# A change to a kernel

A Trainium2 kernel in Tile for eight cores. Each change is traced through the code before it is run; then its result is given, and at the end why.

## The inputs

From the reference program:

~~~python
kernel_name = 'mk_seq_preln_d1_jaxref_r4_b929b8'
~~~

The reference program's inputs, by name, type and shape, before any split over the cores:

~~~text
L0_attn_x: bfloat16 [4, 2048, 256]
L0_attn_W_in: bfloat16 [1024, 256]
L0_attn_conv_w: bfloat16 [512, 1, 4]
L0_attn_conv_b: bfloat16 [512]
L0_attn_W_x: bfloat16 [33, 512]
L0_attn_W_dt: bfloat16 [512, 1]
L0_attn_b_dt: bfloat16 [512]
L0_attn_A_log: bfloat16 [16]
L0_attn_D: bfloat16 [512]
L0_attn_W_out: bfloat16 [256, 512]
L0_ffn_w1_w: bfloat16 [1024, 256]
L0_ffn_w1_s: bfloat16 [1024]
L0_ffn_w2_w: bfloat16 [1024, 256]
L0_ffn_w2_s: bfloat16 [1024]
L0_ffn_h1_w: bfloat16 [1024, 1024]
L0_ffn_h1_s: bfloat16 [1024]
L0_ffn_h2_w: bfloat16 [1024, 1024]
L0_ffn_h2_s: bfloat16 [1024]
L0_ffn_w3_w: bfloat16 [256, 1024]
L0_ffn_w3_s: bfloat16 [256]
~~~

## The kernel

This version passes the check below. Lines that stand in the diff are not repeated here, as marked.

~~~python
import concourse.bass as bass
import concourse.tile as tile
from concourse import mybir
from concourse.masks import make_identity
BF = mybir.dt.bfloat16
# ... lines 6 to 16 stand in the diff
        "L0_ffn_w1_w": (eight, None),
        "L0_ffn_w1_s": (eight,),
        "L0_ffn_w2_w": (eight, None),
        "L0_ffn_w2_s": (eight,),
        "L0_ffn_h1_w": (eight, None),
        "L0_ffn_h1_s": (eight,),
        "L0_ffn_h2_w": (eight, None),
        "L0_ffn_h2_s": (eight,),
        "L0_ffn_w3_w": (eight, None),
        "L0_ffn_w3_s": (eight,),
        "L0_attn_W_out": (eight, None),
        "L0_attn_W_dt": ("hbm", None),
        "L0_attn_b_dt": ("hbm",),
        "L0_attn_D": ("hbm",),
    }
def kernel(tc, ins, outs):
    nc = tc.nc
    out = outs[0]
    x = ins["L0_attn_x"]
    pid = nc.partition_id()
    half = pid % 2
    batch = pid // 2
    with (
# ... lines 40 to 52 stand in the diff
        oth = 256 - half * 256
        for i, off in enumerate((own, oth, 512 + half * 256)):
            nc.sync.dma_start(
                out=wn[:, 2 * i : 2 * i + 2, :],
                in_=w_in[bass.ds(off, 256), :].rearrange("(k p) c -> p k c", p=128),
            )
        wx = cp.tile([33, 4, 128], BF, name="wx")
# ... lines 60 to 96 stand in the diff
            nc.tensor.transpose(pt[:, j, :33], wx[:, j, :], ident[:33, :33])
        nc.vector.tensor_copy(wxT[:], pt[:, :, :33])
        cwf = cp.tile([128, 4, 4], F32, name="cwf")
        nc.vector.tensor_copy(cwf[:], cw[:])
        cbf = cp.tile([128, 4], F32, name="cbf")
        nc.vector.tensor_copy(cbf[:], cb[:])
        bdtf = cp.tile([128, 2], F32, name="bdtf")
        nc.vector.tensor_copy(bdtf[:], bdt[:])
        dskf = cp.tile([128, 2], F32, name="dskf")
        nc.vector.tensor_copy(dskf[:], dsk[:])
# ... lines 107 to 365 stand in the diff
~~~

## The check

Each version is built for the chip and then run in the instruction-level simulator with its race detector on. The run must end, and the outputs must be finite and agree with the reference within bounds. A version can fail by a data race, a semaphore race, a deadlock, NaN or inf, wrong values, a read of memory that it has not written, or a refusal by the build. The simulator fills memory that was never written with NaN and refuses most reads of bytes that still belong to an earlier tile. Tile gives a tile its slot at its first write; tiles of one tag take their slots in the order in which the code first writes them, while other ready work may be reordered; a deadlock over slots is found when the kernel is built.

## Change 1, to the kernel above

~~~diff
--- before.py
+++ after.py
@@ -6,11 +6,11 @@
 F32 = mybir.dt.float32
 ALU = mybir.AluOpType
 ACTF = mybir.ActivationFunctionType
+ENG = mybir.EngineType
 CORES = [list(range(8))]
-SEQ = 2048
-T = 512
-NCH = SEQ // T
-TS = T // 8
+CHUNKS = (256, 512, 512, 512, 256)
+TM = max(CHUNKS)
+STARTS = tuple(sum(CHUNKS[:i]) for i in range(len(CHUNKS)))
 def input_shard_spec():
     eight = ("core_a", "core_b", "hbm")
     return {
@@ -40,13 +40,24 @@
         tc.sbuf_pool(name="const", bufs=1) as cp,
         tc.sbuf_pool(name="work", bufs=2) as wp,
         tc.sbuf_pool(name="scan", bufs=2) as sp,
-        tc.psum_pool(name="pmisc", bufs=3) as pm,
+        tc.psum_pool(name="pmisc", bufs=5) as pm,
         tc.psum_pool(name="py", bufs=1) as py,
-        tc.psum_pool(name="pf", bufs=3) as pf,
         tc.tile_pool(name="dram", bufs=2, space=bass.MemoryType.DRAM) as dp,
     ):
+        xts = {}
+        def load_x(c):
+            T, t0 = CHUNKS[c], STARTS[c]
+            xt = wp.tile([128, TM // 128, 256], BF, name="xt", tag="xt")
+            nc.sync.dma_start(
+                out=xt[:, : T // 128, :],
+                in_=x[bass.ds(batch, 1), t0 : t0 + T, :].rearrange("o (j p) d -> p (o j) d", p=128),
+            )
+            xts[c] = xt
+        load_x(0)
         ident = cp.tile([128, 128], BF, name="ident")
         make_identity(nc, ident[:])
+        mhalf = cp.tile([128, 4], F32, name="mhalf")
+        nc.vector.memset(mhalf[:], -0.5)
         wn = cp.tile([128, 6, 256], BF, name="wn")
         w_in = ins["L0_attn_W_in"]
         own = half * 256
@@ -60,37 +71,37 @@
         cw = cp.tile([128, 4, 4], BF, name="cw")
         cb = cp.tile([128, 4], BF, name="cb")
         for i, off in enumerate((own, oth)):
-            nc.sync.dma_start(
-                out=wx[:, 2 * i : 2 * i + 2, :],
-                in_=ins["L0_attn_W_x"][:, bass.ds(off, 256)].rearrange("r (k p) -> r k p", p=128),
-            )
-            nc.scalar.dma_start(
+            nc.gpsimd.dma_start(
                 out=cw[:, 2 * i : 2 * i + 2, :],
                 in_=ins["L0_attn_conv_w"][bass.ds(off, 256), :, :].rearrange("(k p) o t -> p k (o t)", p=128),
             )
             nc.scalar.dma_start(
+                out=wx[:, 2 * i : 2 * i + 2, :],
+                in_=ins["L0_attn_W_x"][:, bass.ds(off, 256)].rearrange("r (k p) -> r k p", p=128),
+            )
+            nc.gpsimd.dma_start(
                 out=cb[:, 2 * i : 2 * i + 2],
                 in_=ins["L0_attn_conv_b"][bass.ds(off, 256)].rearrange("(k p) -> p k", p=128),
             )
-        bdt = cp.tile([128, 2], BF, name="bdt")
-        nc.scalar.dma_start(out=bdt[:], in_=ins["L0_attn_b_dt"][:].rearrange("(k p) -> p k", p=128))
-        dsk = cp.tile([128, 2], BF, name="dsk")
-        nc.scalar.dma_start(out=dsk[:], in_=ins["L0_attn_D"][:].rearrange("(k p) -> p k", p=128))
         wdt = cp.tile([33, 256], BF, name="wdt")
         nc.vector.memset(wdt[:], 0.0)
         nc.scalar.dma_start(out=wdt[32:33, :], in_=ins["L0_attn_W_dt"][:, :].rearrange("e o -> o e"))
+        bdt = cp.tile([128, 2], BF, name="bdt")
+        nc.scalar.dma_start(out=bdt[:], in_=ins["L0_attn_b_dt"][:].rearrange("(k p) -> p k", p=128))
         alog = cp.tile([128, 16], BF, name="alog")
         nc.scalar.dma_start(out=alog[:], in_=ins["L0_attn_A_log"][:].unsqueeze(0).to_broadcast([128, 16]))
+        dsk = cp.tile([128, 2], BF, name="dsk")
+        nc.gpsimd.dma_start(out=dsk[:], in_=ins["L0_attn_D"][:].rearrange("(k p) -> p k", p=128))
         aneg = cp.tile([128, 16], F32, name="aneg")
         nc.scalar.activation(aneg[:], alog[:], ACTF.Exp)
         nc.vector.tensor_scalar_mul(aneg[:], aneg[:], -1.0)
         winT = cp.tile([128, 2, 6, 128], BF, name="winT")
-        for k in range(2):
-            for g in range(2):
+        for g in range(2):
+            for k in range(2):
                 pt = pm.tile([128, 3, 128], BF, name="pt", tag="m")
                 for j in range(3):
                     nc.tensor.transpose(pt[:, j, :], wn[:, 3 * g + j, 128 * k : 128 * k + 128], ident[:])
-                nc.vector.tensor_copy(winT[:, k, 3 * g : 3 * g + 3, :], pt[:])
+                nc.scalar.copy(winT[:, k, 3 * g : 3 * g + 3, :], pt[:])
         wxT = cp.tile([128, 4, 33], BF, name="wxT")
         pt = pm.tile([128, 4, 64], BF, name="pt", tag="m")
         for j in range(4):
@@ -107,259 +118,497 @@
         cdiag = cp.tile([128, 4, 4, 128], BF, name="cdiag")
         for e in range(4):
             for k in range(4):
-                nc.gpsimd.tensor_scalar_mul(cdiag[:, e, k, :], ident[:], cwf[:, e, k : k + 1])
+                nc.vector.tensor_scalar_mul(cdiag[:, e, k, :], ident[:], cwf[:, e, k : k + 1])
         ddiag = cp.tile([128, 2, 128], BF, name="ddiag")
         for e in range(2):
-            nc.gpsimd.tensor_scalar_mul(ddiag[:, e, :], ident[:], dskf[:, e : e + 1])
+            nc.vector.tensor_scalar_mul(ddiag[:, e, :], ident[:], dskf[:, e : e + 1])
+        state = cp.tile([128, 2, 16], F32, name="state")
+        nc.vector.memset(state[:], 0.0)
         NW1, NH, NW3, NWO = 256, 1024, 256, 128
         o_w1, o_w2, o_wo = 0, NW1, 2 * NW1
         o_h1 = 2 * NW1 + NWO
         o_h2 = o_h1 + NH
         o_w3 = o_h2 + NH
         NTOT = o_w3 + NW3
-        wmine = wp.tile([128, NTOT], BF, name="wmine", tag="oall", bufs=1)
         wall = cp.tile([128, 8, NTOT], BF, name="wall")
-        for nm, sn, rows, cols, off in (
-            ("w1_w", "w1_s", 128, 256, o_w1),
-            ("w2_w", "w2_s", 128, 256, o_w2),
-            ("W_out", None, 32, 512, o_wo),
-            ("h1_w", "h1_s", 128, 1024, o_h1),
-            ("h2_w", "h2_s", 128, 1024, o_h2),
-            ("w3_w", "w3_s", 32, 1024, o_w3),
-        ):
-            pre = "L0_ffn_" if sn else "L0_attn_"
-            wnat = wp.tile([128, 1024], BF, name="wnat", tag="wnat")
-            nc.sync.dma_start(out=wnat[:rows, :cols], in_=ins[pre + nm][:, :])
-            if sn:
-                sc = wp.tile([128, 1], BF, name="sc", tag="sc")
-                nc.scalar.dma_start(out=sc[:rows, :], in_=ins[pre + sn][:].unsqueeze(1))
-                scf = wp.tile([128, 1], F32, name="scf", tag="scf")
-                nc.vector.tensor_copy(scf[:rows, :], sc[:rows, :])
-                nc.vector.tensor_scalar_mul(wnat[:rows, :cols], wnat[:rows, :cols], scf[:rows, :])
-            nb = cols // 128
-            for b0 in range(0, nb, 4):
-                n = min(4, nb - b0)
-                pt = pm.tile([128, n, rows], BF, name="pt", tag="m")
+        def weights():
+            wmine = wp.tile([128, NTOT], BF, name="wmine", tag="oall", bufs=1)
+            loads = []
+            for q, (nm, sn, rows, cols, off) in enumerate(
+                (
+                    ("w1_w", "w1_s", 128, 256, o_w1),
+                    ("w2_w", "w2_s", 128, 256, o_w2),
+                    ("W_out", None, 32, 512, o_wo),
+                    ("h1_w", "h1_s", 128, 1024, o_h1),
+                    ("h2_w", "h2_s", 128, 1024, o_h2),
+                    ("w3_w", "w3_s", 32, 1024, o_w3),
+                )
+            ):
+                pre = "L0_ffn_" if sn else "L0_attn_"
+                wnat = wp.tile([128, 1024], BF, name="wnat", tag=("yall", "yc", "wnat")[q % 3], bufs=1)
+                nc.sync.dma_start(out=wnat[:rows, :cols], in_=ins[pre + nm][:, :])
+                sc = None
+                if sn:
+                    sc = wp.tile([128, 1], BF, name="sc", tag="sc", bufs=5)
+                    nc.sync.dma_start(out=sc[:rows, :], in_=ins[pre + sn][:].unsqueeze(1))
+                loads.append((wnat, sc, rows, cols, off))
+                if q == 2 or q == 5:
+                    yield
+                    for wnat, sc, rows, cols, off in loads:
+                        if sc is not None:
+                            scf = wp.tile([128, 1], F32, name="scf", tag="scf")
+                            nc.vector.tensor_copy(scf[:rows, :], sc[:rows, :])
+                            nc.vector.tensor_scalar_mul(wnat[:rows, :cols], wnat[:rows, :cols], scf[:rows, :])
+                        nb = cols // 128
+                        pt = pm.tile([128, nb, rows], BF, name="pt", tag="m")
+                        for j in range(nb):
+                            nc.tensor.transpose(
+                                pt[:, j, :], wnat[:rows, 128 * j : 128 * j + 128], ident[:rows, :rows]
+                            )
+                        nc.scalar.copy(
+                            wmine[:, off : off + nb * rows].rearrange("p (j r) -> p j r", r=rows), pt[:]
+                        )
+                        yield
+                    loads = []
+            with tc.collective(replica_groups=CORES, shared_outs=[wall[:]], sems=1) as cc:
+                (recv,) = cc.sems
+                cc.remote_dma_broadcast_einops(wall[:], wmine[:], remote_sem=recv, repeat="R p f -> S p R f")
+                cc.wait_inc(recv, 16, acquire=[wall[:]])
+        def ln_stats(src):
+            n = len(src)
+            st = wp.tile([128, 4, 6], F32, name="lnst", tag="lnst")
+            mv = wp.tile([128, 4, 2], F32, name="lnmv", tag="lnmv")
+            rs = wp.tile([128, 4, 1], F32, name="lnrs", tag="lnrs")
+            p = src[0].shape[0]
+            for j in range(n):
+                nc.vector.bn_stats(st[:p, j, :], src[j])
+            for j in range(n):
+                nc.vector.bn_aggr(mv[:p, j, :], st[:p, j, :])
+            nc.vector.tensor_scalar_add(rs[:p, :n, :], mv[:p, :n, 1:2], 1e-5)
+            nc.gpsimd.tensor_tensor(rs[:p, :n, :], rs[:p, :n, :], mhalf[:p, :n].unsqueeze(2), ALU.pow)
+            return mv, rs
+        def ln_norm(src, dst, st):
+            mv, rs = st
+            p = src[0].shape[0]
+            for j in range(len(src)):
+                nc.vector.tensor_scalar(dst[j], src[j], mv[:p, j, 0:1], rs[:p, j, :], ALU.subtract, ALU.mult)
+        halo = cp.tile([128, 4, 4], BF, name="halo")
+        class A:
+            def __init__(self, c):
+                self.c, self.T = c, CHUNKS[c]
+            def stats(self):
+                n = self.T // 128
+                xt = xts.pop(self.c)
+                self.src = [xt[:, j, :] for j in range(n)]
+                self.st = ln_stats(self.src)
+            def norm(self):
+                T, n = self.T, self.T // 128
+                xn = wp.tile([128, TM // 128, 256], BF, name="xn", tag="xn", bufs=1)
+                ln_norm(self.src, [xn[:, j, :] for j in range(n)], self.st)
+                self.xnT = wp.tile([128, 2, TM], BF, name="xnT", tag="xnT")
+                pt = pm.tile([128, 2, TM], BF, name="pt", tag="m")
                 for j in range(n):
-                    nc.tensor.transpose(
-                        pt[:, j, :], wnat[:rows, 128 * (b0 + j) : 128 * (b0 + j) + 128], ident[:rows, :rows]
-                    )
-                nc.any.tensor_copy(
-                    wmine[:, off + b0 * rows : off + (b0 + n) * rows].rearrange("p (j r) -> p j r", r=rows), pt[:]
-                )
-        with tc.collective(replica_groups=CORES, shared_outs=[wall[:]], sems=1) as cc:
-            (recv,) = cc.sems
-            cc.remote_dma_broadcast_einops(wall[:], wmine[:], remote_sem=recv, repeat="R p f -> S p R f")
-            cc.wait_inc(recv, 16, acquire=[wall[:]])
-        xres = cp.tile([128, NCH, 2, 256], BF, name="xres")
-        for c in range(NCH):
-            for b in range(4):
-                nc.scalar.dma_start(
-                    out=xres[64 * (b % 2) : 64 * (b % 2) + 64, c, b // 2, :],
-                    in_=x[b, bass.ds(c * T + pid * TS, TS), :],
-                )
-        state = cp.tile([128, 2, 16], F32, name="state")
-        nc.vector.memset(state[:], 0.0)
-        mhalf = cp.tile([128, 4], F32, name="mhalf")
-        nc.vector.memset(mhalf[:], -0.5)
-        def layernorm(src, dst, n):
-            st = wp.tile([128, n, 6], F32, name="lnst", tag=f"lnst{n}")
-            mv = wp.tile([128, n, 2], F32, name="lnmv", tag=f"lnmv{n}")
-            rs = wp.tile([128, n, 1], F32, name="lnrs", tag=f"lnrs{n}")
-            for j in range(n):
-                nc.vector.bn_stats(st[:, j, :], src[j])
-                nc.vector.bn_aggr(mv[:, j, :], st[:, j, :])
-            nc.vector.tensor_scalar_add(rs[:], mv[:, :, 1:2], 1e-5)
-            nc.gpsimd.tensor_tensor(rs[:], rs[:], mhalf[:, :n].unsqueeze(2), ALU.pow)
-            for j in range(n):
-                nc.vector.tensor_scalar(dst[j], src[j], mv[:, j, 0:1], rs[:, j, :], ALU.subtract, ALU.mult)
-        prev_xpad = [None]
-        def stage_a(c):
-            xt = wp.tile([128, 4, 256], BF, name="xt", tag="xt")
-            nc.sync.dma_start(
-                out=xt[:],
-                in_=x[bass.ds(batch, 1), c * T : (c + 1) * T, :].rearrange("o (j p) d -> p (o j) d", p=128),
-            )
-            xn = wp.tile([128, 4, 256], BF, name="xn", tag="xn")
-            layernorm([xt[:, j, :] for j in range(4)], [xn[:, j, :] for j in range(4)], 4)
-            xnT = wp.tile([128, 2, T], BF, name="xnT", tag="xnT")
-            pt = pm.tile([128, 2, T], BF, name="pt", tag="m")
-            for j in range(4):
-                for k in range(2):
-                    nc.tensor.transpose(
-                        pt[:, k, 128 * j : 128 * j + 128], xn[:, j, 128 * k : 128 * k + 128], ident[:]
-                    )
-            nc.scalar.copy(xnT[:], pt[:])
-            xpad = wp.tile([128, 4, T + 4], BF, name="xpad", tag="xpad")
-            if c == 0:
-                nc.vector.memset(xpad[:, :, 0:4], 0.0)
-            else:
-                nc.gpsimd.tensor_copy(xpad[:, :, 0:4], prev_xpad[0][:, :, T : T + 4])
-            prev_xpad[0] = xpad
-            xc = wp.tile([128, 4, T], BF, name="xc", tag="xc")
-            for e in range(4):
-                pp = pm.tile([128, T], F32, name="pp", tag="m")
-                for k in range(2):
-                    nc.tensor.matmul(pp[:], lhsT=winT[:, k, e, :], rhs=xnT[:, k, :], start=k == 0, stop=k == 1)
-                nc.scalar.copy(xpad[:, e, 4 : T + 4], pp[:])
-            for e in range(4):
-                pp = pm.tile([128, T], F32, name="pp", tag="m")
-                for k in range(4):
-                    nc.tensor.matmul(
-                        pp[:], lhsT=cdiag[:, e, k, :], rhs=xpad[:, e, k + 1 : k + 1 + T], start=k == 0, stop=k == 3
-                    )
-                nc.scalar.activation(xc[:, e, :], pp[:], ACTF.Silu, bias=cbf[:, e : e + 1])
-            ps = pm.tile([33, T], F32, name="ps", tag="m")
-            for e in range(4):
-                nc.tensor.matmul(ps[:], lhsT=wxT[:, e, :], rhs=xc[:, e, :], start=e == 0, stop=e == 3)
-            ssm = wp.tile([33, T], BF, name="ssm", tag="ssm")
-            nc.vector.tensor_copy(ssm[:], ps[:])
-            bcd = dp.tile([32, T], BF, name="bcd", tag="bcd")
-            nc.sync.dma_start(out=bcd[:, :], in_=ssm[0:32, :])
-            bc = wp.tile([128, 32, T], BF, name="bc", tag="bc", bufs=1)
-            for q in range(4):
-                nc.sync.dma_start(
-                    out=bc[:, 8 * q : 8 * q + 8, :],
-                    in_=bcd[8 * q : 8 * q + 8, :].unsqueeze(0).to_broadcast([128, 8, T]),
-                )
-            dt = wp.tile([128, 2, T], BF, name="dt", tag="dt")
-            dtx = wp.tile([128, 2, T], BF, name="dtx", tag="dtx")
-            for e in range(2):
-                pp = pm.tile([128, T], F32, name="pp", tag="m")
-                nc.tensor.matmul(pp[:], lhsT=wdt[:, 128 * e : 128 * e + 128], rhs=ssm[:], start=True, stop=True)
-                nc.scalar.activation(dt[:, e, :], pp[:], ACTF.Softplus, bias=bdtf[:, e : e + 1])
-            nc.vector.tensor_tensor(dtx[:], dt[:], xc[:, 0:2, :], ALU.mult)
-            return xnT, xc, bc, dt, dtx
-        def stage_s(c, st):
-            xnT, xc, bc, dt, dtx = st
-            yy = wp.tile([128, 8, 2, TS], BF, name="yy", tag="yy")
-            for e in range(2):
-                yp = py.tile([128, T], F32, name="yp", tag=f"yp{e}")
-                for k in range(2):
-                    nc.tensor.matmul(yp[:], lhsT=winT[:, k, 4 + e, :], rhs=xnT[:, k, :], start=k == 0, stop=False)
-                nc.tensor.matmul(yp[:], lhsT=ddiag[:, e, :], rhs=xc[:, e, :], start=False, stop=False)
-                for g in range(4):
-                    a = sp.tile([128, 4, T], BF, name="a", tag="a", bufs=2)
-                    u = sp.tile([128, 4, T], BF, name="u", tag="u")
-                    h = sp.tile([128, 4, T], BF, name="h", tag="h")
-                    for d in range(4):
-                        nc.scalar.activation(a[:, d, :], dt[:, e, :], ACTF.Exp, scale=aneg[:, 4 * g + d : 4 * g + d + 1])
-                    ueng = nc.gpsimd if g % 2 else nc.vector
-                    ueng.tensor_tensor(
-                        u[:], bc[:, 4 * g : 4 * g + 4, :], dtx[:, e, :].unsqueeze(1).to_broadcast([128, 4, T]), ALU.mult
-                    )
-                    for d in range(4):
-                        nc.vector.tensor_tensor_scan(
-                            h[:, d, :], a[:, d, :], u[:, d, :], state[:, e, 4 * g + d : 4 * g + d + 1], ALU.mult, ALU.add
-                        )
-                    nc.gpsimd.tensor_copy(state[:, e, 4 * g : 4 * g + 4].unsqueeze(2), h[:, :, T - 1 : T])
-                    hc = sp.tile([128, 4, T], BF, name="hc", tag="hc")
-                    nc.gpsimd.tensor_tensor(hc[:], h[:], bc[:, 16 + 4 * g : 20 + 4 * g, :], ALU.mult)
-                    for d in range(4):
-                        nc.tensor.matmul(yp[:], lhsT=ident[:], rhs=hc[:, d, :], start=False, stop=(g == 3 and d == 3))
-                nc.scalar.activation(
-                    yy[:, :, e, :], yp[:].rearrange("p (s i) -> p s i", s=8), ACTF.Silu
-                )
-            yall = wp.tile([128, 8, 2, TS], BF, name="yall", tag="yall")
-            with tc.collective(replica_groups=CORES, shared_outs=[yall[:]], sems=1) as cc:
-                (recv,) = cc.sems
-                inc = cc.remote_dma_broadcast_einops(
-                    yall[:].rearrange("p r k i -> p (r k i)"),
-                    yy[:].rearrange("p s k i -> p (s k i)"),
-                    remote_sem=recv,
-                    rearrange="R p (S f) -> S p (R f)",
-                )
-                cc.wait_inc(recv, inc, acquire=[yall[:]])
-            return yall
-        def stage_f(c, yall):
-            x1 = wp.tile([128, 2, 256], F32, name="x1", tag="x1")
-            for m in range(2):
-                po = pf.tile([128, 256], F32, name="po", tag="f")
-                for r in range(4):
-                    h_, k = r // 2, r % 2
-                    lh = wp.tile([128, 2, TS], BF, name="lh", tag="lh", bufs=3)
-                    nc.gpsimd.tensor_copy(lh[:, 0, :], yall[:, 4 * m + h_, k, :])
-                    nc.gpsimd.tensor_copy(lh[:, 1, :], yall[:, 4 * m + 2 + h_, k, :])
-                    nc.tensor.matmul(
-                        po[:],
-                        lhsT=lh[:].rearrange("p a b -> p (a b)"),
-                        rhs=wall[:, :, o_wo + 32 * r : o_wo + 32 * r + 32],
-                        start=r == 0,
-                        stop=r == 3,
-                    )
-                nc.vector.tensor_tensor(x1[:, m, :], po[:], xres[:, c, m, :], ALU.add)
-            xn = wp.tile([128, 2, 256], BF, name="xn2", tag="xn2")
-            layernorm([x1[:, m, :] for m in range(2)], [xn[:, m, :] for m in range(2)], 2)
-            zT = wp.tile([128, 2, 256], BF, name="zT", tag="zT")
-            pt = pf.tile([128, 2, 256], BF, name="ptf", tag="f")
-            for m in range(2):
-                for k in range(2):
-                    nc.tensor.transpose(pt[:, k, 128 * m : 128 * m + 128], xn[:, m, 128 * k : 128 * k + 128], ident[:])
-            nc.vector.tensor_copy(zT[:], pt[:])
-            g1 = wp.tile([128, 8, 256], BF, name="g1", tag="g1", bufs=1)
-            for o in range(8):
-                pz = pf.tile([128, 2, 256], F32, name="pz", tag="f")
-                for w, off in enumerate((o_w1, o_w2)):
+                    for k in range(2):
+                        nc.tensor.transpose(
+                            pt[:, k, 128 * j : 128 * j + 128], xn[:, j, 128 * k : 128 * k + 128], ident[:]
+                        )
+                nc.scalar.copy(self.xnT[:, :, :T], pt[:, :, :T])
+            def inproj(self):
+                T = self.T
+                self.xpad = xpad = wp.tile([128, 4, TM + 4], BF, name="xpad", tag="xpad", bufs=1)
+                if self.c == 0:
+                    nc.vector.memset(xpad[:, :, 0:4], 0.0)
+                else:
+                    nc.scalar.copy(xpad[:, :, 0:4], halo[:])
+                for e in range(4):
+                    pp = pm.tile([128, TM], F32, name="pp", tag="m")
                     for k in range(2):
                         nc.tensor.matmul(
-                            pz[:, w, :],
-                            lhsT=wall[:, o, off + 128 * k : off + 128 * k + 128],
-                            rhs=zT[:, k, :],
+                            pp[:, :T], lhsT=winT[:, k, e, :], rhs=self.xnT[:, k, :T], start=k == 0, stop=k == 1
+                        )
+                    nc.scalar.copy(xpad[:, e, 4 : T + 4], pp[:, :T])
+                nc.scalar.copy(halo[:], xpad[:, :, T : T + 4])
+            def conv(self):
+                T = self.T
+                self.xc = wp.tile([128, 4, TM], BF, name="xc", tag="xc")
+                for e in range(4):
+                    pp = pm.tile([128, TM], F32, name="pp", tag="m")
+                    for k in range(4):
+                        nc.tensor.matmul(
+                            pp[:, :T],
+                            lhsT=cdiag[:, e, k, :],
+                            rhs=self.xpad[:, e, k + 1 : k + 1 + T],
                             start=k == 0,
-                            stop=k == 1,
-                        )
-                sg = wp.tile([128, 256], BF, name="sg", tag="sg")
-                nc.scalar.activation(sg[:], pz[:, 0, :], ACTF.Silu)
-                nc.vector.tensor_tensor(g1[:, o, :], pz[:, 1, :], sg[:], ALU.mult)
-            src = g1
-            for l, off in enumerate((o_h1, o_h2)):
+                            stop=k == 3,
+                        )
+                    nc.scalar.activation(self.xc[:, e, :T], pp[:, :T], ACTF.Silu, bias=cbf[:, e : e + 1])
+            def ssm_(self):
+                T = self.T
+                ps = pm.tile([33, TM], F32, name="ps", tag="m")
+                for e in range(4):
+                    nc.tensor.matmul(
+                        ps[:, :T], lhsT=wxT[:, e, :], rhs=self.xc[:, e, :T], start=e == 0, stop=e == 3
+                    )
+                ssm = wp.tile([33, TM], BF, name="ssm", tag="ssm")
+                nc.scalar.copy(ssm[:, :T], ps[:, :T])
+                bcd = dp.tile([32, T], BF, name="bcd", tag="bcd")
+                nc.sync.dma_start(out=bcd[:, :], in_=ssm[0:32, :T])
+                self.bb, self.cc = [], []
+                for q in range(4):
+                    for lst, nm, r in ((self.bb, "bb", 4 * q), (self.cc, "cc_", 16 + 4 * q)):
+                        dst = wp.tile([128, 4, TM], BF, name=nm, tag=nm, bufs=6 if nm == "bb" else 5)
+                        nc.sync.dma_start(
+                            out=dst[:, :, :T],
+                            in_=bcd[r : r + 4, :].unsqueeze(0).to_broadcast([128, 4, T]),
+                        )
+                        lst.append(dst)
+                self.dt = wp.tile([128, 2, TM], BF, name="dt", tag="dt")
+                for e in range(2):
+                    pp = pm.tile([128, TM], F32, name="pp", tag="m")
+                    nc.tensor.matmul(
+                        pp[:, :T], lhsT=wdt[:, 128 * e : 128 * e + 128], rhs=ssm[:, :T], start=True, stop=True
+                    )
+                    nc.scalar.activation(self.dt[:, e, :T], pp[:, :T], ACTF.Softplus, bias=bdtf[:, e : e + 1])
+            def dtx_(self):
+                T = self.T
+                self.dtx = wp.tile([128, 2, TM], BF, name="dtx", tag="dtx")
+                nc.vector.tensor_tensor(
+                    self.dtx[:, :, :T], self.dt[:, :, :T], self.xc[:, 0:2, :T], ALU.mult
+                )
+        class S:
+            def __init__(self, a):
+                self.a, self.c, self.T = a, a.c, a.T
+                self.av, self.hv = {}, {}
+            def exps(self, i):
+                T, g, e = self.T, i // 2, i % 2
+                t = sp.tile([128, 4, TM], BF, name="a", tag="a", bufs=5)
+                for d in range(4):
+                    nc.scalar.activation(
+                        t[:, d, :T], self.a.dt[:, e, :T], ACTF.Exp, scale=aneg[:, 4 * g + d : 4 * g + d + 1]
+                    )
+                self.av[i] = t
+            def yinit(self):
+                T, a = self.T, self.a
+                self.yp = []
+                for e in range(2):
+                    yp = py.tile([128, TM], F32, name="yp", tag=f"yp{e}")
+                    for k in range(2):
+                        nc.tensor.matmul(
+                            yp[:, :T], lhsT=winT[:, k, 4 + e, :], rhs=a.xnT[:, k, :T], start=k == 0, stop=False
+                        )
+                    nc.tensor.matmul(yp[:, :T], lhsT=ddiag[:, e, :], rhs=a.xc[:, e, :T], start=False, stop=False)
+                    self.yp.append(yp)
+            def scan(self, i, mid=None):
+                T, g, e = self.T, i // 2, i % 2
+                a = self.av.pop(i)
+                u = sp.tile([128, 4, TM], BF, name="u", tag="u")
+                h = sp.tile([128, 4, TM], BF, name="h", tag="h", bufs=3)
+                self.hv[i] = h
+                nc.vector.tensor_tensor(
+                    u[:, :, :T],
+                    self.a.bb[g][:, :, :T],
+                    self.a.dtx[:, e, :T].unsqueeze(1).to_broadcast([128, 4, T]),
+                    ALU.mult,
+                )
+                for p in range(2):
+                    for d in (2 * p, 2 * p + 1):
+                        nc.vector.tensor_tensor_scan(
+                            h[:, d, :T],
+                            a[:, d, :T],
+                            u[:, d, :T],
+                            0.0 if self.c == 0 else state[:, e, 4 * g + d : 4 * g + d + 1],
+                            ALU.mult,
+                            ALU.add,
+                        )
+                    if p == 0 and mid:
+                        mid()
+                    nc.gpsimd.tensor_copy(
+                        state[:, e, 4 * g + 2 * p : 4 * g + 2 * p + 2].unsqueeze(2), h[:, 2 * p : 2 * p + 2, T - 1 : T]
+                    )
+                    nc.gpsimd.tensor_tensor(
+                        h[:, 2 * p : 2 * p + 2, :T],
+                        h[:, 2 * p : 2 * p + 2, :T],
+                        self.a.cc[g][:, 2 * p : 2 * p + 2, :T],
+                        ALU.mult,
+                    )
+            def dsum(self, i):
+                T, g, e = self.T, i // 2, i % 2
+                h = self.hv.pop(i)
+                for d in range(4):
+                    nc.tensor.matmul(
+                        self.yp[e][:, :T], lhsT=ident[:], rhs=h[:, d, :T], start=False, stop=(g == 3 and d == 3)
+                    )
+            def gate(self):
+                T, ts = self.T, self.T // 8
+                self.yy = wp.tile([128, 8, 2, ts], BF, name="yy", tag="yy", bufs=1)
+                for e in range(2):
+                    nc.scalar.activation(
+                        self.yy[:, :, e, :], self.yp[e][:, :T].rearrange("p (s i) -> p s i", s=8), ACTF.Silu
+                    )
+        class F:
+            def __init__(self, s):
+                self.c, self.T, self.yy = s.c, s.T, s.yy
+                self.ts, self.nt = self.T // 8, self.T // 2
+                self.nm, self.rows = max(1, self.nt // 128), min(128, self.nt)
+            def send(self):
+                ts, pid_ = self.ts, pid
+                self.yall = wp.tile([128, 8, 2, ts], BF, name="yall", tag="yall", bufs=1)
+                with tc.collective(replica_groups=CORES, shared_outs=[self.yall[:]], sems=1) as cc:
+                    (recv,) = cc.sems
+                    inc = cc.remote_dma_broadcast_einops(
+                        self.yall[:].rearrange("p r k i -> p (r k i)"),
+                        self.yy[:].rearrange("p s k i -> p (s k i)"),
+                        remote_sem=recv,
+                        rearrange="R p (S f) -> S p (R f)",
+                    )
+                    cc.wait_inc(recv, inc, acquire=[self.yall[:]])
+                t0 = STARTS[self.c]
+                self.xr = wp.tile([128, TM // 256, 256], BF, name="xr", tag="xr")
+                for b in range(4):
+                    p0, m = (b * ts) % 128, (b * ts) // 128
+                    nc.sync.dma_start(out=self.xr[p0 : p0 + ts, m, :], in_=x[b, bass.ds(t0 + pid * ts, ts), :])
+            def outproj(self):
+                nt, rows = self.nt, self.rows
+                yv = self.yall[:].rearrange("p (b h) k i -> p b h k i", h=2)
+                yc = wp.tile([128, 4, 256], BF, name="yc", tag="yc", bufs=1)
+                for r in range(4):
+                    nc.vector.tensor_copy(
+                        yc[:, r, :nt].rearrange("p (b i) -> p b i", b=4), yv[:, :, r // 2, r % 2, :]
+                    )
+                self.px = px = py.tile([128, TM // 256, 256], F32, name="px", tag="px")
+                for m in range(self.nm):
+                    for r in range(4):
+                        nc.tensor.matmul(
+                            px[:rows, m, :],
+                            lhsT=yc[:, r, 128 * m : 128 * m + rows],
+                            rhs=wall[:, :, o_wo + 32 * r : o_wo + 32 * r + 32],
+                            start=r == 0 and m == 0,
+                            stop=False,
+                            skip_group_check=True,
+                        )
+                    nc.tensor.matmul(
+                        px[:rows, m, :],
+                        lhsT=ident[:rows, :rows],
+                        rhs=self.xr[:rows, m, :],
+                        start=False,
+                        stop=True,
+                        skip_group_check=True,
+                    )
+            def stats(self):
+                self.src = [self.px[: self.rows, m, :] for m in range(self.nm)]
+                self.st = ln_stats(self.src)
+            def norm(self):
+                nt, rows = self.nt, self.rows
+                xn = wp.tile([128, TM // 256, 256], BF, name="xn2", tag="xn2", bufs=1)
+                ln_norm(self.src, [xn[:rows, m, :] for m in range(self.nm)], self.st)
+                self.zT = wp.tile([128, 2, 256], BF, name="zT", tag="zT", bufs=1)
+                pt = pm.tile([128, 2, 256], BF, name="ptf", tag="m")
+                for m in range(self.nm):
+                    for k in range(2):
+                        nc.tensor.transpose(
+                            pt[:, k, 128 * m : 128 * m + rows],
+                            xn[:rows, m, 128 * k : 128 * k + 128],
+                            ident[:rows, :rows],
+                        )
+                nc.scalar.copy(self.zT[:, :, :nt], pt[:, :, :nt])
+            def glu(self):
+                nt = self.nt
+                self.sg = wp.tile([128, 8, 256], BF, name="sg", tag="hh0", bufs=1)
+                self.z2 = wp.tile([128, 8, 256], BF, name="z2", tag="g1", bufs=1)
+                for o in range(0, 8, 2):
+                    for dst, off in ((self.sg, o_w1), (self.z2, o_w2)):
+                        pz = pm.tile([128, 2, 256], F32, name="pz", tag="m")
+                        for q in range(2):
+                            for k in range(2):
+                                nc.tensor.matmul(
+                                    pz[:, q, :nt],
+                                    lhsT=wall[:, o + q, off + 128 * k : off + 128 * k + 128],
+                                    rhs=self.zT[:, k, :nt],
+                                    start=k == 0,
+                                    stop=k == 1,
+                                )
+                        if dst is self.sg:
+                            nc.scalar.activation(dst[:, o : o + 2, :nt], pz[:, :, :nt], ACTF.Silu)
+                        else:
+                            nc.scalar.copy(dst[:, o : o + 2, :nt], pz[:, :, :nt])
+            def gmul(self, p):
+                v = slice(4 * p, 4 * p + 4)
+                nc.vector.tensor_tensor(
+                    self.z2[:, v, : self.nt], self.z2[:, v, : self.nt], self.sg[:, v, : self.nt], ALU.mult
+                )
+                self.src_ = self.z2
+            def hid(self, l):
+                nt, off = self.nt, (o_h1, o_h2)[l]
                 dst = wp.tile([128, 8, 256], BF, name=f"hh{l}", tag=("hh0", "g1")[l], bufs=1)
-                for o in range(8):
-                    pz = pf.tile([128, 256], F32, name="pz", tag="f")
+                for o2 in range(4):
+                    pz = pm.tile([128, 2, 256], F32, name="pz", tag="m")
+                    for q in range(2):
+                        for k in range(8):
+                            nc.tensor.matmul(
+                                pz[:, q, :nt],
+                                lhsT=wall[:, 2 * o2 + q, off + 128 * k : off + 128 * k + 128],
+                                rhs=self.src_[:, k, :nt],
+                                start=k == 0,
+                                stop=k == 7,
+                            )
+                    nc.scalar.activation(dst[:, 2 * o2 : 2 * o2 + 2, :nt], pz[:, :, :nt], ACTF.Gelu)
+                    yield
+                self.src_ = dst
+            def w3(self):
+                rows, nm = self.rows, self.nm
+                for m in range(nm):
                     for k in range(8):
                         nc.tensor.matmul(
-                            pz[:],
-                            lhsT=wall[:, o, off + 128 * k : off + 128 * k + 128],
-                            rhs=src[:, k, :],
-                            start=k == 0,
+                            self.px[:rows, m, :],
+                            lhsT=self.src_[:, k, 128 * m : 128 * m + rows],
+                            rhs=wall[:, :, o_w3 + 32 * k : o_w3 + 32 * k + 32],
+                            start=False,
                             stop=k == 7,
-                        )
-                    nc.scalar.activation(dst[:, o, :], pz[:], ACTF.Gelu)
-                src = dst
-            osend = wp.tile([128, 2, 256], BF, name="osend", tag="osend")
-            for m in range(2):
-                po = pf.tile([128, 256], F32, name="po", tag="f")
-                for k in range(8):
-                    nc.tensor.matmul(
-                        po[:],
-                        lhsT=src[:, k, 128 * m : 128 * m + 128],
-                        rhs=wall[:, :, o_w3 + 32 * k : o_w3 + 32 * k + 32],
-                        start=k == 0,
-                        stop=k == 7,
-                    )
-                nc.vector.tensor_tensor(osend[:, m, :], po[:], x1[:, m, :], ALU.add)
-            oall = wp.tile([128, 8, 2, 256], BF, name="oall", tag="oall", bufs=1)
-            with tc.collective(replica_groups=CORES, shared_outs=[oall[:]], sems=1) as cc:
-                (recv,) = cc.sems
-                inc = cc.remote_dma_broadcast_einops(
-                    oall[:].rearrange("p r m d -> p r (m d)"),
-                    osend[:].rearrange("p m d -> p (m d)"),
-                    remote_sem=recv,
-                    repeat="R p f -> S p R f",
-                )
-                cc.wait_inc(recv, inc, acquire=[oall[:]])
-            for b in range(4):
-                nc.sync.dma_start(
-                    out=out[b, c * T : (c + 1) * T, :].rearrange("(r i) d -> i r d", r=8),
-                    in_=oall[64 * (b % 2) : 64 * (b % 2) + 64, :, b // 2, :],
-                )
-        pend = None
-        sts = {0: stage_a(0)}
-        for c in range(NCH):
-            yall = stage_s(c, sts.pop(c))
-            if c + 1 < NCH:
-                sts[c + 1] = stage_a(c + 1)
-            if pend is not None:
-                stage_f(*pend)
-            pend = (c, yall)
-        stage_f(*pend)
+                            skip_group_check=True,
+                        )
+                self.osend = wp.tile([128, nm, 256], BF, name="osend", tag="osend", bufs=1)
+                nc.scalar.copy(self.osend[:rows], self.px[:rows, :nm, :])
+            def finish(self):
+                nm, ts, T = self.nm, self.ts, self.T
+                oall = wp.tile([128, 8, nm, 256], BF, name="oall", tag="oall", bufs=1)
+                with tc.collective(replica_groups=CORES, shared_outs=[oall[:]], sems=1) as cc:
+                    (recv,) = cc.sems
+                    inc = cc.remote_dma_broadcast_einops(
+                        oall[:].rearrange("p r m d -> p r (m d)"),
+                        self.osend[:].rearrange("p m d -> p (m d)"),
+                        remote_sem=recv,
+                        repeat="R p f -> S p R f",
+                    )
+                    cc.wait_inc(recv, inc, acquire=[oall[:]])
+                t0 = STARTS[self.c]
+                for b in range(4):
+                    p0, m = (b * ts) % 128, (b * ts) // 128
+                    nc.sync.dma_start(
+                        out=out[b, t0 : t0 + T, :].rearrange("(r i) d -> i r d", r=8),
+                        in_=oall[p0 : p0 + ts, :, m, :],
+                    )
+        def run(gen, k=None):
+            while k is None or k > 0:
+                try:
+                    next(gen)
+                except StopIteration:
+                    return
+                if k is not None:
+                    k -= 1
+        n = len(CHUNKS)
+        with tc.manual_schedule():
+            a = A(0)
+            a.stats()
+            a.norm()
+            a.inproj()
+            a.conv()
+            a.ssm_()
+            load_x(1)
+            w = weights()
+            run(w, 1)
+            nxt = A(1)
+            nxt.stats()
+            a.dtx_()
+            s = S(a)
+            for i in range(3):
+                s.exps(i)
+            f_old = f = s_old = None
+            for c in range(n):
+                last = c + 1 == n
+                s.scan(0)
+                if f_old:
+                    run(f_old.g2)
+                if not last:
+                    nxt.norm()
+                    nxt.inproj()
+                if c == 0:
+                    s.yinit()
+                s.exps(3)
+                if s_old:
+                    s_old.dsum(7)
+                    s_old.gate()
+                    f = F(s_old)
+                    f.send()
+                if not last:
+                    nxt.conv()
+                    if c + 2 < n:
+                        load_x(c + 2)
+                s.scan(1)
+                if f_old:
+                    f_old.w3()
+                    f_old.finish()
+                    f_old = None
+                if c > 0:
+                    s.yinit()
+                s.dsum(0)
+                if not last:
+                    nxt.ssm_()
+                s.exps(4)
+                s.scan(2)
+                s.dsum(1)
+                if not last:
+                    nxt.dtx_()
+                s.exps(5)
+                if c == 0:
+                    run(w, 3)
+                if f:
+                    f.outproj()
+                s.scan(3, f.stats if f else None)
+                s.dsum(2)
+                if c == 0:
+                    run(w, 2)
+                if f:
+                    f.norm()
+                    f.glu()
+                s.exps(6)
+                s.scan(4)
+                s.dsum(3)
+                if c == 0:
+                    run(w)
+                s.exps(7)
+                s.scan(5, (lambda: f.gmul(0)) if f else None)
+                s.dsum(4)
+                if f:
+                    f.gmul(1)
+                    g1 = f.hid(0)
+                    run(g1, 2)
+                s.scan(6)
+                s.dsum(5)
+                if f:
+                    run(g1)
+                if c + 2 < n:
+                    nn = A(c + 2)
+                    nn.stats()
+                ns = None
+                if not last:
+                    ns = S(nxt)
+                    ns.exps(0)
+                    ns.exps(1)
+                s.scan(7)
+                s.dsum(6)
+                if f:
+                    f.g2 = f.hid(1)
+                    run(f.g2, 2)
+                if not last:
+                    ns.exps(2)
+                    nxt = nn if c + 2 < n else None
+                    s_old, s = s, ns
+                    f_old = f
+            s.dsum(7)
+            s.gate()
+            g = F(s)
+            g.send()
+            if f:
+                run(f.g2)
+                f.w3()
+                f.finish()
+            g.outproj()
+            g.stats()
+            g.norm()
+            g.glu()
+            g.gmul(0)
+            g.gmul(1)
+            run(g.hid(0))
+            run(g.hid(1))
+            g.w3()
+            g.finish()
~~~

### Trace

1. Hunk by hunk.
 - Header: chunks 256, 512, 512, 512, 256; TM is 512.
 - Pools: pm has 5 buffers, pf is gone, py gains tag px; `load_x` and `mhalf` move up.
 - Constant loads move among the gpsimd, scalar and sync queues; copies of winT go to ACT; cdiag and ddiag go to DVE.
 - `weights()` becomes a generator; wnat rotates over tags yall, yc and wnat, one buffer each; sc has 5.
 - Classes A, S and F replace the stages; bb has 6 buffers, cc_ has 5, a has 5, h has 3; halo, hh0, g1 and px are shared across chunks.
 - The driver issues everything inside `with tc.manual_schedule():`.

2. PSUM. Tag m takes 5 banks; yp0, yp1 and px take one each, which makes 8. Among the largest tag-m tiles are [128, 2, 512] bf16, [128, 8, 128] bf16 and [128, 2, 256] fp32, each 2048 bytes. All eight banks are used and none is exceeded.

3. SBUF in bytes per partition. Const: wall 47104, cdiag 4096, wn 3072, winT 3072, wx 1024, with the small tiles about 60480. Work: bb 24576, cc_ 20480, xc 8192, oall 8192, xt, xnT, dt, dtx, hh0 and g1 4096 each, xpad 4128, seven 2048-byte items (xn, ssm, yy, yall, yc, wnat, xr), three of 1024, and small tiles, about 108100. Scan: a 20480, u 8192, h 12288, so 40960. The sum is about 209540, against about 208 KiB usable. It fits narrowly.

4. Is px correct when two m groups share a bank? The first matmul has `start=r == 0 and m == 0`, which clears the bank's bits. The m=1 columns 256 to 511 are then clear and are overwritten first, then accumulated. `w3` later uses `start=False`, so it adds onto the residual sum. This agrees with the Trainium skill's PSUM page: the first-matmul flag clears bits over the bank, and later matmuls add only where bits are set. In glu and hid, q=0 finishes all its k before q=1 clears the bits, so its finished data stays.

5. Indices. With T=512, ts=64, nt=256 and nm=2, xr rows start at 0 and 64 for m 0 and 1. With T=256, ts=32, nt=128 and nm=1, they start at 0, 32, 64 and 96. `halo` takes `xpad[:, :, T : T + 4]`, the last four inputs, and the next chunk reads it before rewriting it. The state is skipped only for c == 0. These hold.

6. Do the rotating work tiles have their old readers earlier in the code? xnT and xc of chunk c+1 replace chunk c-1, whose yinit ran an iteration before. dt and dtx likewise. For h, scan(0) comes with only the old h7 alive, and three slots exist. For a, the live count stays below 5. sg's reader gmul precedes hid(0)'s write to hh0, and hid(0) precedes hid(1)'s write to g1. yp of chunk c is started after `s_old.gate()`. All of these are released by earlier code.

7. bb and cc_ are different. `ssm_` of chunk 1 runs in iteration c=0 after scan(1). Per q it issues bb, then cc_, all on `nc.sync`. The chunk-0 cc_ tiles 0 to 3 fill four of five slots. In chunk 1, q=0 takes the fifth; q=1 needs cc_0, read by scans 0 and 1; q=2 needs cc_1, read by scans 2 and 3; q=3 needs cc_2, read by scans 4 and 5, since `g = i // 2`. bb with six slots has q=3 needing bb_1, read by scans 2 and 3. So the last cc_ DMA waits for the Pool multiply of scan(5), which stands later in the code.

8. Is that wait harmless? It is if nothing needed by scan(5) stands behind it on sync. The generator, by hand: `run(w, 1)` issues the loads q=0 to 2 before the loop and stops at the first yield. `run(w, 3)`, after exps(5), treats those three items. `run(w, 2)`, after scan(3), first resumes with the loads q=3, 4 and 5: `nc.sync.dma_start(out=wnat[:rows, :cols], ...)` and `nc.sync.dma_start(out=sc[:rows, :], ...)`. It yields, then treats h1_w: `nc.vector.tensor_copy(scf[:rows, :], sc[:rows, :])`. These loads follow the chunk-1 cc_ q=3 DMA on the sync queue.

9. The DVE then has, in code order, scan(3), the scf copy of h1_w, its `tensor_scalar_mul`, scan(4), and after `run(w)` scan(5). The scf copy needs the sc DMA, which stands on sync behind the cc_ q=3 DMA. That DMA needs the Pool read of cc_2 in scan(5), which needs the DVE's scan(5) output h, which stands behind the scf copy. The circle is closed.

10. Can the waiting DMA be passed by the later loads? The Trainium skill's DMA page says that a DMA's semaphore wait is made on the issuing sequencer before dispatch, so a blocked DMA holds what follows on that queue. sc has five buffers and five users, so no slot of its own delays it; the wnat slots were released by the transposes of the first three items. Only order holds it. The remaining escape is a scheduler that moves ready loads ahead of the blocked DMA, or scan(4) and scan(5) ahead of the scf copy. The section is under `tc.manual_schedule()`, whose name points to the written order; its body is not printed.

11. Would later iterations show the same? There the sync queue holds the next iteration's output and xr DMAs behind cc_ q=3. `f.outproj` needs xr, but its sync loads come in `f.send()`, before `nxt.ssm_()`. `load_x(c + 2)` is also earlier. So only c=0, through the weight loads, closes a circle.

12. Weighing. PSUM, space, indices and the accumulation bits hold. The one fault found is the circle of steps 7 to 9: sync on Pool, Pool on DVE, DVE on sync, over the slot of cc_2. It follows in the written order, and a slot deadlock is found at build. The doubt is whether the manual section lets ready work pass. The forecast is a deadlock.

Verdict before the run: it deadlocks (chance of passing: 30 in 100).

### Result

The version deadlocked.

~~~text
concourse.bass_interp.DeadlockException: Deadlock detected!
Tile cc__476 (needed by I-477, InstDMACopy from kernel.py::260) is waiting for a slot of tag 'cc_' (without tag= or offset=, a tile's tag is its name) of pool 'work' (bufs=5); all of that tag's slots are held by cc__296, cc__300, cc__464, cc__468, cc__472.
If the tiles on a line above must be live at the same time, raise bufs= for their tag or give some of them another tag.
Core 0, ins I-548, InstDMACopy from kernel.py::149 deadlocked waiting for instruction I-477, InstDMACopy from kernel.py::260 to start in instruction I-548
Core 0, ins I-550, InstDMACopy from kernel.py::153 deadlocked waiting for instruction I-548, InstDMACopy from kernel.py::149 to start in instruction I-550
Core 0, ins I-552, InstDMACopy from kernel.py::149 deadlocked waiting for instruction I-550, InstDMACopy from kernel.py::153 to start in instruction I-552
Core 0, ins I-554, InstDMACopy from kernel.py::153 deadlocked waiting for instruction I-550, InstDMACopy from kernel.py::153 to start in instruction I-554
Core 0, ins I-554, InstDMACopy from kernel.py::153 deadlocked waiting for instruction I-552, InstDMACopy from kernel.py::149 to start in instruction I-554
Core 0, ins I-556, InstDMACopy from kernel.py::149 deadlocked waiting for instruction I-554, InstDMACopy from kernel.py::153 to start in instruction I-556
Core 0, ins I-558, InstDMACopy from kernel.py::153 deadlocked waiting for instruction I-554, InstDMACopy from kernel.py::153 to start in instruction I-558
Core 0, ins I-560, InstTensorCopy from kernel.py::160 deadlocked waiting for instruction I-550, InstDMACopy from kernel.py::153 to complete in instruction I-560
Core 0, ins I-561, InstTensorScalarPtr from kernel.py::161 deadlocked waiting for instruction I-560, InstTensorCopy from concourse/k
~~~

## Trying a fix

Steps 7 to 10 found it: cc__476, the fourth chunk-1 `cc_`, lacks a slot while cc__296 and cc__300 live; I-477 blocks weight load I-548, and scf copy I-560 blocks scan(5). A sixth buffer overruns SBUF by step 3's total; another queue costs none.

~~~diff
--- before.py
+++ after.py
@@ -147,9 +147,9 @@
                 pre = "L0_ffn_" if sn else "L0_attn_"
                 wnat = wp.tile([128, 1024], BF, name="wnat", tag=("yall", "yc", "wnat")[q % 3], bufs=1)
-                nc.sync.dma_start(out=wnat[:rows, :cols], in_=ins[pre + nm][:, :])
+                nc.gpsimd.dma_start(out=wnat[:rows, :cols], in_=ins[pre + nm][:, :])
                 sc = None
                 if sn:
                     sc = wp.tile([128, 1], BF, name="sc", tag="sc", bufs=5)
-                    nc.sync.dma_start(out=sc[:rows, :], in_=ins[pre + sn][:].unsqueeze(1))
+                    nc.gpsimd.dma_start(out=sc[:rows, :], in_=ins[pre + sn][:].unsqueeze(1))
                 loads.append((wnat, sc, rows, cols, off))
                 if q == 2 or q == 5:
~~~

On the Pool queue the second weight loads follow scan(3) and precede scan(4); their `wnat` slots wait only for transposes already issued. DVE then reaches scan(5), Pool releases cc__300's predecessor cc__296, and sync proceeds. Later iterations put no needed sync load between `ssm_` and scan(5). No space is added. The risk is a Pool-queue cycle or a second fault, in values or space, that the build stop hid. Chance of passing: 77 in 100.

The patched version passed the check.

The run confirms that the circle is gone and that no second fault showed in the check; the patched version was not run on a chip. The patch cures the fault: the second loads leave the queue of the blocked broadcast. It gives up the sync queue for the weights, and Pool work behind them waits for their slots. Moving the first batch was not tested alone. Taking one `a` buffer for a sixth `cc_` is another place to mend, untried.

## Why change 1 failed

The rule comes from the message: under `tc.manual_schedule()` a queue's later instruction waits for the earlier one to start, and a tile waits for its slot. Under `tc.manual_schedule()` a blocked DMA therefore holds every load behind it, even one whose own slot is free. The printed message breaks off at I-561, the scaling of `h1_w`; the links from there to scan(5) on DVE and to the Pool read of cc__296 come from the code.

Before the change, the code issued and scaled all weights ahead of the chunk loop. `stage_a(c + 1)`, with its `bc` broadcasts, stood after the whole of `stage_s(c)`, so the readers that free the slot came first.

On a chip. The build stops while the instructions are being ordered, so no program exists and nothing reaches a chip.

The trace in hindsight. Steps 7 to 9 decided it, and they hold.

Step 10 left open whether ready work could pass under `tc.manual_schedule()`, whose body is not printed. The message closes that for this queue: the weight load waits for the broadcast to start. Step 11 held that only c=0 closes a circle. The patch moved only the weight loads, all of which are issued before the loop or at c=0, and the patched version ran to the end, which agrees.

To carry over. When a loop prefetches the next chunk into a rotating tag in written order, find the reader that frees each slot. Then check that this reader does not wait, directly or through the queues of other engines, for anything queued behind the blocked DMA.
